# A change to a kernel

A Trainium2 kernel in raw Bass. Each change is traced through the code before it is run; then its result is given, and at the end why.

## The inputs

From the reference program:

~~~python
kernel_name = 'mk_gnn_ffn_d4_gnn_r8_9f68f3'
~~~

The reference program's inputs, by name, type and shape:

~~~text
x: float32 [2500, 256]
src: int32 [80000]
dst: int32 [80000]
L0_gnn_W_l: float32 [256, 256]
L0_gnn_W_r: float32 [256, 256]
L0_gnn_b_r: float32 [256]
L0_ffn_Wr: float32 [256, 8]
L0_ffn_br: float32 [8]
L0_ffn_W1: float32 [8, 256, 512]
L0_ffn_b1: float32 [8, 512]
L0_ffn_W2: float32 [8, 512, 256]
L0_ffn_b2: float32 [8, 256]
L0_ffn_gamma: float32 [256]
L0_ffn_beta: float32 [256]
L1_gnn_W: float32 [256, 256]
L1_gnn_b: float32 [256]
L1_gnn_gamma: float32 [256]
L1_gnn_beta: float32 [256]
L1_ffn_router_w1: float32 [256, 128]
L1_ffn_router_b1: float32 [128]
L1_ffn_router_w2: float32 [128, 6]
L1_ffn_router_b2: float32 [6]
L1_ffn_expert_w1: float32 [6, 256, 256]
L1_ffn_expert_b1: float32 [6, 256]
L1_ffn_expert_w2: float32 [6, 256, 256]
L1_ffn_expert_b2: float32 [6, 256]
L1_ffn_expert_w3: float32 [6, 256, 256]
L1_ffn_expert_b3: float32 [6, 256]
L2_gnn_W1: float32 [256, 1024]
L2_gnn_b1: float32 [1024]
L2_gnn_W2: float32 [1024, 256]
L2_gnn_b2: float32 [256]
L2_ffn_gamma: float32 [256]
L2_ffn_beta: float32 [256]
L2_ffn_Wr: float32 [256, 8]
L2_ffn_br: float32 [8]
L2_ffn_W1: float32 [8, 256, 512]
L2_ffn_b1: float32 [8, 512]
L2_ffn_W2: float32 [8, 512, 256]
L2_ffn_b2: float32 [8, 256]
L3_gnn_W: float32 [256, 64]
L3_gnn_Wl: float32 [4, 64]
L3_gnn_Wr: float32 [4, 64]
L3_gnn_b: float32 [64]
L3_ffn_Wr: float32 [256, 8]
L3_ffn_br: float32 [8]
L3_ffn_W1: float32 [8, 256, 256]
L3_ffn_b1: float32 [8, 256]
L3_ffn_g1: float32 [8, 256]
L3_ffn_be1: float32 [8, 256]
L3_ffn_m1: float32 [8, 256]
L3_ffn_v1: float32 [8, 256]
L3_ffn_W2: float32 [8, 256, 256]
L3_ffn_b2: float32 [8, 256]
L3_ffn_g2: float32 [8, 256]
L3_ffn_be2: float32 [8, 256]
L3_ffn_m2: float32 [8, 256]
L3_ffn_v2: float32 [8, 256]
L3_ffn_Wo: float32 [8, 256, 256]
L3_ffn_bo: float32 [8, 256]
~~~

## The kernel

This version passes the check below. Parts that the changes do not touch are left out, as marked.

~~~python
from contextlib import ExitStack
import concourse.bass as bass
from concourse import mybir
F32 = mybir.dt.float32
F32R = mybir.dt.float32r
F16 = mybir.dt.float16
I32 = mybir.dt.int32
ALU = mybir.AluOpType
ACT = mybir.ActivationFunctionType
AX = mybir.AxisListType
P = 128
N = 2500
# ... lines 13 to 16 left out
BLK = 512
NB = NP // BLK
TB = BLK // P
# ... lines 20 to 50 left out
    def step(self, ins):
        ins.then_inc(self.sem, 1)
        self.n = self.n + 1
# ... lines 54 to 62 left out
def phase_setup(nc, m, x, src, dst):
# ... lines 64 to 85 left out
    ):
# ... lines 87 to 120 left out
        def _(dve):
# ... lines 122 to 161 left out
            dve.sem_inc(turned_rng, 1)
# ... lines 163 to 199 left out
def stats_steps(own, dve, st, mean, var, tmp, twice):
    own.step(dve.tensor_tensor(mean, st[:, :, 1], st[:, :, 4], ALU.add))
    own.step(dve.tensor_tensor(tmp, st[:, :, 1], st[:, :, 4], ALU.subtract))
    own.join(dve.tensor_tensor(var, st[:, :, 2], st[:, :, 5], ALU.add))
    own.step(dve.tensor_scalar(mean, mean, 0.5, None, ALU.mult))
    own.step(dve.tensor_scalar(var, var, 1.0 / D, None if twice else EPS, ALU.mult, *(() if twice else (ALU.add,))))
    own.join(dve.tensor_tensor(tmp, tmp, tmp, ALU.mult))
    own.join(dve.scalar_tensor_tensor(var, tmp, 0.25, var, ALU.mult, ALU.add))
    if twice:
        own.join(dve.tensor_scalar(var, var, 1.0 + EPS, EPS * EPS, ALU.mult, ALU.add))
RSQRT_SEED = 1597463007.0
def pool_norm(own, pool, st, mean, var, tmp, rstd, off, twice=False, scale=None):
    own.step(pool.tensor_tensor(mean, st[:, :, 1], st[:, :, 4], ALU.add))
    own.step(pool.tensor_tensor(tmp, st[:, :, 1], st[:, :, 4], ALU.subtract))
    own.join(pool.tensor_tensor(var, st[:, :, 2], st[:, :, 5], ALU.add))
    own.step(pool.tensor_scalar(mean, mean, 0.5, None, ALU.mult))
# ... lines 216 to 223 left out
    own.join(pool.tensor_copy(rstd.bitcast(I32), tmp))
    for _ in range(3):
        own.join(pool.tensor_tensor(tmp, rstd, rstd, ALU.mult))
        own.join(pool.tensor_tensor(tmp, tmp, var, ALU.mult))
        own.join(pool.tensor_scalar(tmp, tmp, -0.5, 1.5, ALU.mult, ALU.add))
        own.join(pool.tensor_tensor(rstd, rstd, tmp, ALU.mult))
    if scale is not None:
        own.join(pool.tensor_tensor(rstd, rstd, scale, ALU.mult))
    own.join(pool.tensor_tensor(tmp, mean, rstd, ALU.mult))
    own.join(pool.tensor_scalar(off, tmp, -1.0, None, ALU.mult))
def prepare(nc, m, mats, all_stored, ahead):
# ... lines 235 to 265 left out
    ):
        @block.sync
        def _(sp):
# ... lines 269 to 272 left out
            sp.sem_inc(written, 1)
# ... lines 274 to 340 left out
        def _(dve):
# ... lines 342 to 347 left out
            dve.sem_inc(root, 1)
# ... lines 349 to 406 left out
def phase_counts(nc, m, mats):
    sem = nc.alloc_semaphore
    built, slot_free = sem("onehots_built"), sem("onehots_used")
    x_own, want_root, root = sem("x_stats"), sem("x_var"), sem("x_root")
# ... lines 411 to 414 left out
    with (
        nc.sbuf_tensor("x_st", [P, NT, 6], F32) as x_st,
        nc.sbuf_tensor("x_stat", [P, 3, NT], F32) as x_stat,
# ... lines 418 to 420 left out
    ):
# ... lines 422 to 427 left out
        ):
# ... lines 429 to 439 left out
            def _(dve):
# ... lines 441 to 465 left out
                mean, var, tmp = (x_stat[:, i, :] for i in range(3))
                for t in range(NT):
                    own.step(dve.bn_stats(x_st[:, t, :], m.x[:, t, :]))
                dve.wait_ge(x_own, NT)
                stats_steps(own, dve, x_st, mean, var, tmp, False)
                dve.sem_inc(want_root, 1)
# ... lines 472 to 476 left out
            def _(pe):
                regs = [pe.alloc_register(f"strip_units{i}") for i in range(GT * QS)]
                need, at, inside = unit_registers(pe, "pe")
                pe.sem_inc(slot_free, SR)
# ... lines 481 to 528 left out
            def _(act):
                act.sem_inc(low_out, 4)
                act.sem_inc(row_out, 2)
# ... lines 532 to 539 left out
                def copy_row(t, u, b, stored):
# ... lines 541 to 543 left out
                    cut = slice(b * BLK, (b + 1) * BLK)
                    act.activation(row[:, u, :, cut], tps[:, (u + b) % 2, :, :], ACT.Copy,
# ... lines 546 to 567 left out
                act.wait_ge(want_root, 1)
# ... lines 569 to 599 left out
def phase_norm(nc, m, name, src, out, outT=None, gamma=None, beta=None, scale=None, finish=None, kept=None, twice=False,
               ahead=None):
    sem = nc.alloc_semaphore
    dve_own, want_root, root, rooted, normed, ready = (
        sem(f"{name}_{s}") for s in ("dve", "want_root", "root", "rooted", "normed", "ready"))
# ... lines 605 to 608 left out
    with (
        nc.sbuf_tensor(f"{name}_st", [P, NT, 6], F32) as st,
        nc.sbuf_tensor(f"{name}_mean", [P, NT], F32) as mean,
        nc.sbuf_tensor(f"{name}_var", [P, NT], F32) as var,
        nc.sbuf_tensor(f"{name}_tmp", [P, NT], F32) as tmp,
        nc.sbuf_tensor(f"{name}_off", [P, NT], F32) as off,
# ... lines 615 to 617 left out
    ):
# ... lines 619 to 637 left out
        def _(dve):
            own = Steps(dve, dve_own)
            for t in range(NT):
                dve.bn_stats(st[:, t, :], src[:, t, :]).then_inc(dve_own, 1)
            own.n = NT
            dve.wait_ge(dve_own, NT)
            stats_steps(own, dve, st, mean[:, :], var[:, :], tmp[:, :], twice)
            dve.tensor_copy(var[:, :], var[:, :]).then_inc(want_root, 1)
# ... lines 646 to 649 left out
            if by_act:
                dve.scalar_tensor_tensor(off[:, :], mean[:, :], -1.0, tmp[:, :], ALU.mult, ALU.mult).then_inc(rooted, 1)
            for b in range(NB):
                for t in range(b * TB, (b + 1) * TB):
                    if b not in by_act:
                        dve.tensor_scalar(out[:, t, :], src[:, t, :], mean[:, t:t + 1], tmp[:, t:t + 1],
# ... lines 656 to 672 left out
        def _(act):
            act.wait_ge(want_root, 1)
# ... lines 675 to 677 left out
            for b in by_act:
                for t in range(b * TB, (b + 1) * TB):
                    act.activation(out[:, t, :], src[:, t, :], ACT.Identity, bias=off[:, t:t + 1],
# ... lines 681 to 700 left out
def phase_gather(nc, m, name, y, kind, first, row=None, w=None, w_self=None, bias=None, gamma=None, beta=None, kept=None, ahead=None, bn=None):
# ... lines 702 to 706 left out
    with (
# ... lines 708 to 713 left out
        nc.sbuf_tensor(f"{name}_st", [P, 2, NT, 6], F32) as st,
        nc.sbuf_tensor(f"{name}_stat", [P, 2, 3, NT], F32) as stat,
        nc.sbuf_tensor(f"{name}_off", [P, NT], F32) as off,
# ... lines 717 to 724 left out
    ):
# ... lines 726 to 732 left out
        want_root, root, off_made, scaled, ready, turned, turned_out, affine_in, stored = (
            sem(f"{name}_{n}") for n in ("want_root", "root", "off_made", "scaled", "ready", "turned", "turned_out",
# ... lines 735 to 787 left out
        def _(pe):
# ... lines 789 to 797 left out
            for b in range(NB):
# ... lines 799 to 840 left out
                if kind == "mean":
# ... lines 842 to 862 left out
        def _(act):
            def take_root(b, i):
                act.wait_ge(want_root, b * ROOTS + i + 1)
                var = stat[:, i, 1, b * TB:(b + 1) * TB]
                act.activation(var, var, ACT.Sqrt).then_inc(root, 1)
            def norm_part(b):
                take_root(b, 0)
                if kind == "loop":
                    act.wait_ge(off_made, b + 1)
                    for t in range(b * TB, (b + 1) * TB):
                        act.activation(m.o[:, t, :], m.o[:, t, :], ACT.Identity, bias=off[:, t:t + 1],
                                       scale=stat[:, 0, 2, t:t + 1]).then_inc(scaled, 1)
                    take_root(b, 1)
# ... lines 876 to 887 left out
            for b in range(NB):
                act.wait_ge(lin_mm, b)
                if kind == "mean":
# ... lines 891 to 897 left out
        def _(dve):
# ... lines 899 to 905 left out
            def stats(b, i, src):
                cut = slice(b * TB, (b + 1) * TB)
                for t in range(b * TB, (b + 1) * TB):
                    own.step(dve.bn_stats(st[:, i, t, :], src[:, t, :]))
                dve.wait_ge(own.sem, own.n)
                mean, var, tmp = (stat[:, i, j, cut] for j in range(3))
                stats_steps(own, dve, st[:, i, cut, :], mean, var, tmp, False)
                dve.sem_inc(want_root, 1)
                dve.wait_ge(root, b * ROOTS + i + 1)
                own.join(dve.reciprocal(tmp, var))
                return mean, tmp
            def scale_x(b, i):
                for t in range(b * TB, (b + 1) * TB):
                    dve.tensor_scalar(x_out[:, t, :], m.x[:, t, :], stat[:, i, 0, t:t + 1], stat[:, i, 2, t:t + 1],
                                      ALU.subtract, ALU.mult).then_inc(ready, 1)
            def add_to_x(b):
                v, xv = part(m.o, b), part(m.x, b)
                mean, tmp = stats(b, 0, m.o)
                dve.scalar_tensor_tensor(off[:, b * TB:(b + 1) * TB], mean, -1.0, tmp, ALU.mult, ALU.mult).then_inc(off_made, 1)
# ... lines 925 to 930 left out
            for b in range(NB):
                if kind == "keep":
                    dve.wait_ge(agg_mm, b + 1)
                    cut = slice(b * BLK, (b + 1) * BLK)
                    dve.scalar_tensor_tensor(m.xT[:, :, cut], ps[:, :, :], AGG_SCALE,
                                             m.dinv_row[:, cut].unsqueeze(1).to_broadcast([P, DK, BLK]), ALU.mult,
                                             ALU.mult).then_inc(agg_out, 1)
                    if bn is not None and b == BN_AT:
# ... lines 939 to 941 left out
                        dve.sem_inc(bn_dve, 1)
                        for i in range(2):
                            own.join(dve.tensor_scalar(v_sb[:, i, 4, :], v_sb[:, i, 4, :], 1e-3, None, ALU.add))
                        dve.sem_inc(bn_dve, 1)
# ... lines 946 to 953 left out
                        dve.sem_inc(bn_dve, 1)
                    continue
                dve.wait_ge(lin_mm, b + 1)
                for q in range(TB):
                    t = b * TB + q
                    if kind == "mean":
# ... lines 960 to 1017 left out
def phase_routed(nc, m, name, kind, EX, wr, br, widths, mats, biases, bout, func, RB, held, wr1=None, br1=None):
# ... lines 1019 to 1028 left out
    NPT = NBK * RT
# ... lines 1030 to 1051 left out
    with ExitStack() as ctx:
        sb = lambda n, shape, dt=F32: ctx.enter_context(nc.sbuf_tensor(f"{name}_{n}", shape, dt))
# ... lines 1054 to 1059 left out
        with ExitStack() as wctx:
# ... lines 1061 to 1078 left out
            with ExitStack() as rctx:
                rb = lambda n, shape, dt=F32: rctx.enter_context(nc.sbuf_tensor(f"{name}_{n}", shape, dt))
# ... lines 1081 to 1109 left out
                put, get, off = (rb(n, [P, NPT]) for n in ("put", "get", "off"))
# ... lines 1111 to 1116 left out
                with nc.Block() as block:
# ... lines 1118 to 1232 left out
                    def _(dve):
                        own = Steps(dve, dve_own)
                        asked = [0]
                        def exp():
                            dve.sem_inc(want_exp, 1)
# ... lines 1238 to 1251 left out
                        if r.late:
                            own.join(dve.tensor_tensor(s.d, s.m2, s.m1, ALU.subtract))
                            dve.sem_inc(want_exp, 1)
# ... lines 1255 to 1283 left out
                        dve.sem_inc(hot_high, 1)
                        dve.tensor_tensor(highs[:, :, 1, :], hit[:, :, :],
                                          tile_no[:, :].unsqueeze(2).to_broadcast([P, 2 * NT, NPT]), ALU.mult)
                        for u in range(2):
                            cut = slice(u * NT, (u + 1) * NT)
                            dve.tensor_tensor(lows[:, cut, :], lo_no[:, :].unsqueeze(1).to_broadcast([P, NT, P]),
                                              flat_lo[:, cut].unsqueeze(2).to_broadcast([P, NT, P]),
# ... lines 1291 to 1299 left out
                        own.join(dve.scalar_tensor_tensor(off[:, :], put[:, :], float(P), trash[:, :], ALU.is_lt, ALU.mult))
                        own.step(dve.tensor_tensor(get[:, :], get[:, :], put[:, :], ALU.add))
                        own.join(dve.scalar_tensor_tensor(off[:, :], put[:, :], -float(P), off[:, :], ALU.add, ALU.add))
                        own.step(dve.tensor_scalar(get[:, :], get[:, :], float(P), 0.0, ALU.subtract, ALU.max))
                        own.join(dve.tensor_copy(r.put_i[:, :], off[:, :]))
                        own.join(dve.tensor_copy(r.get_i[:, :], get[:, :]))
            routed_blocks(nc, m, name, r, pair_w)
def routed_blocks(nc, m, name, r, pair_w):
# ... lines 1308 to 1332 left out
    with ExitStack() as ctx:
        sb = lambda n, shape, dt=F32: ctx.enter_context(nc.sbuf_tensor(f"{name}_{n}", shape, dt))
# ... lines 1335 to 1347 left out
        with nc.Block() as block:
# ... lines 1349 to 1391 left out
            def _(pe):
                expert = {}
                def side(i, s, b, k, cut):
                    if r.held and i == NH:
                        return r.w_parts[i][s][:, ds(expert[b], 1), k, cut].rearrange("p a n -> p (a n)")
                    return r.w_parts[i][s][:, b % 2, k, cut]
# ... lines 1398 to 1406 left out
                def layer(i, b):
# ... lines 1408 to 1410 left out
                    for f in range(FT[i]):
                        if b:
                            pe.wait_ge(h_act[i], (b - 1) * FT[i] + f + 1)
                        for k in range(KT[i]):
                            for j, (a, c) in enumerate(PARTS):
                                mm = pe.matmul(h_ps[i][:, f, 0:RB], side(i, a, b, k, slice(f * P, (f + 1) * P)),
# ... lines 1417 to 1419 left out
                def last(b):
# ... lines 1421 to 1427 left out
                    for q in range(RT):
# ... lines 1429 to 1431 left out
                        for k in range(KT[NH]):
                            for j, (a, c) in enumerate(PARTS):
                                mm = pe.matmul(y_ps[:, n % 2, q % YQ, :], h_parts[-1][c][:, b % 2, k, q * P:(q + 1) * P],
                                               side(NH, a, b, k, slice(0, D)), start=(k == 0 and j == 0),
# ... lines 1436 to 1474 left out
            def _(dve):
# ... lines 1476 to 1506 left out
                for b in range(HB):
# ... lines 1508 to 1515 left out
                    dve.sem_inc(summed[b], 1)
def phase_experts(nc, m, name, EX, func, widths, mats, biases, dest, picked=False, bn=None, loaded=0, dense=None, row=None, behind=None, closing=None):
# ... lines 1518 to 1526 left out
    y_mm, y_add = (sem(f"{name}_{s}") for s in ("y_mm", "y_add"))
# ... lines 1528 to 1536 left out
    if dense:
# ... lines 1538 to 1544 left out
        want_root, root = sem(f"{name}_want_root"), sem(f"{name}_root")
    with ExitStack() as ctx:
        sb = lambda n, shape, dt=F32: ctx.enter_context(nc.sbuf_tensor(f"{name}_{n}", shape, dt))
# ... lines 1548 to 1551 left out
        h_home = o_flat if dense else m.dinv_row if behind else xT_flat
# ... lines 1553 to 1561 left out
        if picked:
            r = Mem()
            wr_sb, br_sb = sb("wr", [P, DK, RX]), sb("br", [P, RX])
            lg, wd, mean = sb("lg", [P, 1, RX]), sb("wd", [P, 1, RX]), sb("mean", [P, DK])
# ... lines 1566 to 1582 left out
        if behind:
            gamma, beta, kept, wr, br = behind
            EX_R = wr.shape[1]
            (b_loaded, st_made, p_own, p_norm, d_own, d_norm, want_root, root, scaled, turned, turned_out, rows_ready, stored,
             lgT_made, lgT_out, back_made, turned_late) = (sem(f"{name}_{s}") for s in (
                 "b_loaded", "st_made", "p_own", "p_norm", "d_own", "d_norm", "want_root", "root", "scaled", "turned",
# ... lines 1589 to 1594 left out
            st, stat = m.wd[:, :, 0:6], m.deg_part[:, :, 0:5].rearrange("p t j -> p j t")
            lgT = m.dinv_row[0:EX_R, :]
            BY_POOL = NB - 2
# ... lines 1598 to 1601 left out
        if closing:
            c_gamma, c_scale, c_ahead = closing
            (g_in, c_ahead_in, c_own, c_pool, first_st, first_norm, sum_st, sum_norm, want_root, root, c_scaled) = (
                sem(f"{name}_{s}") for s in (
                    "g_in", "ahead_in", "c_own", "c_pool", "first_st", "first_norm", "sum_st", "sum_norm", "want_root", "root",
# ... lines 1607 to 1609 left out
            BY_POOL = NB - 2
            def c_cut(lo, hi):
                cut = slice(lo * TB, hi * TB)
                return [c_st[:, cut, :]] + [c_stat[:, i, cut] for i in range(5)]
# ... lines 1614 to 1633 left out
        def load_pair(eng, e2):
            for u in range(2):
# ... lines 1636 to 1640 left out
                if isinstance(e2, int) and not picked and u < loaded:
                    eng.sem_inc(w_in[u], 16 * NL)
                elif isinstance(e2, int) and dense and u == 0:
                    for i in range(NL):
                        eng.dma_start(w_sb[i][:, u, :, :], mats[i](e)).then_inc(w_first[i], 16)
                    eng.sem_inc(w_in[u], 16 * NL)
# ... lines 1647 to 1662 left out
        def _(sp):
# ... lines 1664 to 1669 left out
            if behind:
# ... lines 1671 to 1696 left out
        def _(pool):
# ... lines 1698 to 1700 left out
            if behind:
                own = Steps(pool, p_own)
                for b in range(BY_POOL):
                    cut = slice(b * TB, (b + 1) * TB)
                    pool.wait_ge(st_made, b + 1)
                    pool_norm(own, pool, st[:, cut, :], *(stat[:, i, cut] for i in range(5)), twice=True)
                    pool.sem_inc(p_norm, 1)
# ... lines 1708 to 1712 left out
            if closing:
                own = Steps(pool, c_pool)
                for b in range(BY_POOL + 1):
                    if b < BY_POOL:
                        pool.wait_ge(first_st, b + 1)
                        pool_norm(own, pool, *c_cut(b, b + 1))
                        pool.sem_inc(first_norm, 1)
                    if b:
                        pool.wait_ge(sum_st, b)
                        pool_norm(own, pool, *c_cut(b - 1, b), scale=c_scale[:, (b - 1) * TB:b * TB])
                        pool.sem_inc(sum_norm, 1)
# ... lines 1724 to 1728 left out
        def _(pe):
# ... lines 1730 to 1758 left out
            def last(e2, v, routing=False):
# ... lines 1760 to 1766 left out
                for q in range(TB):
# ... lines 1768 to 1774 left out
                    pe.wait_ge(y_add, n * TB + (q + 1))
# ... lines 1776 to 1819 left out
            def pair(e2, more, routing=False):
                for v in range(per_pair):
                    if NH == 2:
                        layer1(e2, v)
                    if routing and v:
                        pe.wait_ge(y_add, v * TB + TB)
# ... lines 1826 to 1853 left out
            pe.sem_inc(y_mm, YC)
            if NH == 2:
                pe.sem_inc(h_mm[1], HC)
            if dense:
                turn_x(0)
                turn_x(1)
            layer0(0, 0)
            if dense:
                logits(0)
                turn_x(2)
            if pairs > 1:
                if dense:
                    pair(0, True, True)
                with pe.Fori(1 if dense else 0, pairs - 1) as e2:
                    pair(e2, True)
            pair(pairs - 1, False)
            if behind:
                def behind_turn(b):
                    if b < BY_POOL:
                        pe.wait_ge(rows_ready, b + 1)
                    else:
                        pe.wait_ge(scaled, (b + 1) * TB)
                    if b >= 2:
                        pe.wait_ge(turned_out, (b - 1) * DK)
                    for k in range(DK):
                        for q in range(TB):
                            mm = pe.transpose(turned_at(b, k)[:, q * P:(q + 1) * P], m.o[:, b * TB + q, k * P:(k + 1) * P],
                                              m.ident[:, :])
                        mm.then_inc(turned, 1)
                def behind_logits(b):
                    if b < BY_POOL:
                        pe.wait_ge(turned_out, (b + 1) * DK)
                    else:
                        pe.wait_ge(turned_late, (b - BY_POOL + 1) * DK)
                    if b >= 2:
                        pe.wait_ge(lgT_out, b - 1)
                    for k in range(DK):
                        mm = pe.matmul(y_ps[0:EX_R, b % 2, :], wr_sb[:, k, :], m.xT[:, k, b * BLK:(b + 1) * BLK],
                                       start=(k == 0), stop=(k == DK - 1))
                    mm.then_inc(lgT_made, 1)
                def behind_back(b):
                    pe.wait_ge(lgT_out, b + 1)
                    for t in range(b * TB, (b + 1) * TB):
                        mm = pe.transpose(y_ps[:, 2, t * EX_R:(t + 1) * EX_R], lgT[:, t * P:(t + 1) * P], m.ident[0:EX_R, 0:EX_R])
                    mm.then_inc(back_made, 1)
                pe.wait_ge(h_act[0], (per_pair + 1) * FT[0])
# ... lines 1900 to 1918 stand in the diff
            for i in range(NH):
                act.sem_inc(h_act[i], FT[i])
            def hidden(i, e2, v):
                u, b = v // NB, v % NB
                n = e2 * per_pair + v
                if i == NH - 1:
                    act.wait_ge(y_mm, n * TB + (YC - TB))
                else:
                    act.wait_ge(h_mm[i + 1], n * FT[i + 1] + (HC - FT[i + 1]))
                if b == 0:
                    act.wait_ge(b_in[u], (e2 + 1) * (16 * NH))
                for f in range(FT[i]):
                    act.wait_ge(h_mm[i], n * FT[i] + (f + 1 + (HC if i else 0)))
                    bias = b_sb[i][:, u, 0, f:f + 1]
                    scale = 1.0 if bn is None else b_sb[i][:, u, 1, f:f + 1]
                    act.wait_ge(h_low[i], n * FT[i] + (f + 1))
                    w = width(b)
                    act.activation(h_sb[i][:, f, 0:w], h_ps[i][:, f, 0:w], func, bias=bias, scale=scale)
                    act.activation(h_parts[i][0][:, v % 2, f, 0:w], h_ps[i][:, f, 0:w], func, bias=bias,
                                   scale=scale).then_inc(h_act[i], 1)
            def high_weights(e2, u, layers=range(NL), first=False):
                if not first:
                    act.wait_ge(w_in[u], (e2 + 1) * (16 * NL))
                for i in layers:
                    if first:
                        act.wait_ge(w_first[i], 16)
                    act.activation(w_parts[i][0][:, u, :, :], w_sb[i][:, u, :, :], ACT.Copy).then_inc(w_high[u], 1)
            def high_x(b):
                cut = slice(b * BLK, (b + 1) * BLK)
                if dense:
                    act.wait_ge(x_turned, b + 1)
                    act.activation(x_part(0, b), turned_x(b), ACT.Copy).then_inc(x_high, 1)
                    return
                act.activation(x_parts[0][:, :, cut], m.xT[:, :, cut], ACT.Copy).then_inc(x_high, 1)
            def scale_rows(b):
                if b < BY_POOL:
                    act.wait_ge(p_norm, b + 1)
                else:
                    act.wait_ge(d_norm, b - BY_POOL + 1)
                for t in range(b * TB, (b + 1) * TB):
                    act.activation(m.o[:, t, :], m.x[:, t, :], ACT.Identity, bias=stat[:, 4, t:t + 1],
                                   scale=stat[:, 3, t:t + 1]).then_inc(scaled, 1)
            def take_root(b):
                var = stat[:, 1, b * TB:(b + 1) * TB]
                act.wait_ge(want_root, b - BY_POOL + 1)
                act.activation(var, var, ACT.Sqrt).then_inc(root, 1)
# ... lines 1965 to 1970 left out
            def closing_root(i):
                var = c_cut(*((3, 4), (4, 5), (3, 5))[i])[2]
                act.wait_ge(want_root, i + 1)
# ... lines 1974 to 1978 left out
            def behind_out(b):
                act.wait_ge(lgT_made, b + 1)
                act.activation(lgT[:, b * BLK:(b + 1) * BLK], y_ps[0:EX_R, b % 2, :], ACT.Identity, bias=br_sb).then_inc(lgT_out, 1)
# ... lines 1982 to 1990 left out
            def pair(e2, more, routing=False):
                for v in range(per_pair):
# ... lines 1993 to 2010 left out
                    if behind and 0 <= v - NB - 1 < BY_POOL:
                        scale_rows(v - NB - 1)
                    if closing and 0 <= v - NB - 2 < BY_POOL - 1:
# ... lines 2014 to 2021 left out
            if picked:
                act.activation(x_parts[0][:, 1, 0:N], m.xT[:, 1, 0:N], ACT.Copy, accum_out=mean[:, 1:2]).then_inc(x_high, 1)
                act.activation(x_parts[0][:, 0, 0:N], m.xT[:, 0, 0:N], ACT.Copy).then_inc(x_high, 1)
                for i, ap in enumerate((lg[:, :, :], lg[:, :, :], r.d)):
                    act.wait_ge(want_exp, i + 1)
                    act.activation(ap, ap, ACT.Exp).then_inc(exped, 1)
                act.wait_ge(r_pe, 2)
                act.activation(w_row[0:RX, :], y_ps[0:RX, 1, D:D + P], ACT.Copy).then_inc(w_turned, 1)
            if dense:
                high_weights(0, 0, (0,), True)
                high_x(0)
                high_x(1)
                high_weights(0, 0, range(1, NL), True)
            else:
                if not picked:
                    high_x(0)
                high_weights(0, 0)
            if dense:
                act.wait_ge(r_loaded, 32)
                act.activation(wr_parts[0][:, :, :], wr_sb[:, :, :], ACT.Copy).then_inc(wr_high, 1)
            elif not picked:
                for b in range(1, NB):
                    high_x(b)
            if not dense:
                act.wait_ge(x_low, NB)
            hidden(0, 0, 0)
            if dense:
                copy_logits(0)
                high_x(2)
                tail_root(act, m, want_root, root, NT - TB, NT)
            if pairs > 1:
                if dense:
                    pair(0, True, True)
                with act.Fori(1 if dense else 0, pairs - 1) as e2:
                    pair(e2, True)
            pair(pairs - 1, False)
            if closing:
                act.wait_ge(sum_norm, BY_POOL)
                scale_sums(range((BY_POOL - 1) * TB, BY_POOL * TB))
                closing_root(1)
                closing_root(2)
                act.wait_ge(c_scaled, 1)
                scale_sums(range(BY_POOL * TB, BY_POOL * TB + TB))
            if behind:
                act.wait_ge(b_loaded, 96)
# ... lines 2067 to 2078 stand in the diff
            if not picked:
                dve.sem_inc(y_add, TB)
            for i in range(NH):
                dve.sem_inc(h_low[i], FT[i])
            own = Steps(dve, sem(f"{name}_dve"))
            if picked:
                r_own = Steps(dve, r_dve)
                asked = [0]
                def exp():
                    dve.sem_inc(want_exp, 1)
                    asked[0] += 1
                    dve.wait_ge(exped, asked[0])
                L, no = lg[:, :, :], m.expert_no[:, 0:1, 0:RX]
                r_own.join(dve.tensor_reduce(mean[:, 0:1], m.xT[:, 0, 0:N], AX.X, ALU.add))
                dve.wait_ge(x_high, 1)
                r_own.join(dve.tensor_scalar(mean[:, :], mean[:, :], 1.0 / N, None, ALU.mult))
                dve.tensor_copy(mean_w[:, :, :], mean[:, :].unsqueeze(2).to_broadcast([P, DK, P])).then_inc(mean_in, 1)
                dve.wait_ge(r_loaded, 48)
                dve.wait_ge(r_pe, 1)
                r_own.join(dve.tensor_tensor(L, y_ps[:, 0:1, D:D + RX], br_sb[:, :].unsqueeze(1), ALU.add))
                softmax_steps(r_own, dve, exp, L, r.m1, r.tmp, 1, RX)
                capacity = float(-(-N * 5 // (4 * RX)))
                r_own.join(dve.tensor_scalar(r.rest, L, float(N), None, ALU.mult))
                r_own.join(dve.reciprocal(r.rest, r.rest))
                r_own.join(dve.tensor_scalar(r.rest, r.rest, capacity, 1.0, ALU.mult, ALU.min))
                r_own.join(dve.tensor_tensor(L, L, r.rest, ALU.mult))
                softmax_steps(r_own, dve, exp, L, r.m1, r.tmp, 1, RX)
                top2_picks(r_own, dve, L, r, no, 1, RX)
                r_own.step(dve.tensor_scalar(m.picks[0:1, 0:1], r.i1[0:1, :], 8.0, None, ALU.add))
                r_own.join(dve.tensor_scalar(m.picks[0:1, 1:2], r.i2[0:1, :], 8.0, None, ALU.add))
                dve.sem_inc(picks_made, 1)
                top2_weights(r_own, dve, exp, r)
                r_own.step(dve.tensor_tensor(r.hot1, r.hot1, r.w1.unsqueeze(2).to_broadcast([P, 1, RX]), ALU.mult))
                r_own.step(dve.tensor_copy(m.pair_w[:, 0:1], r.w1))
                r_own.step(dve.tensor_copy(m.pair_w[:, 1:2], r.w2))
                r_own.join(dve.tensor_tensor(r.hot2, r.hot2, r.w2.unsqueeze(2).to_broadcast([P, 1, RX]), ALU.mult))
                dve.tensor_tensor(wd[:, :, :], r.hot1, r.hot2, ALU.add).then_inc(w_ready, 1)
                dve.wait_ge(x_high, 2)
            def x_rest(b):
                cut = slice(b * BLK, b * BLK + (width(b) if picked else BLK))
                if not picked:
                    dve.wait_ge(x_high, b + 1)
# ... lines 2121 to 2123 left out
                dve.tensor_tensor(x_parts[1][:, :, cut], m.xT[:, :, cut], x_parts[0][:, :, cut].bitcast(F32),
# ... lines 2125 to 2133 left out
            def last_stats():
                x_own = Steps(dve, x_dve)
                for t in range(NT - TB, NT):
                    x_own.step(dve.bn_stats(m.tail_st[:, t, :], m.x[:, t, :]))
                dve.wait_ge(x_dve, x_own.n)
                tail_norm(x_own, dve, m, want_root, root, NT - TB, NT)
# ... lines 2140 to 2151 left out
            else:
                if not picked:
                    x_rest(0)
                    low_weights(dve, 0, 0, 0, first_low)
                for b in range(0 if picked else 1, NB):
                    x_rest(b)
            r_own = Steps(dve, r_dve) if dense else None
            def route(i):
                lo, hi = (TB * b for b in ROUTED[i])
                L, T, at = lg[:, lo:hi, :], hi - lo, top[:, lo:hi]
                raw = y_ps[:, BACK[i], 0:T * EX].rearrange("p (t e) -> p t e", e=EX)
                wide = lambda a: a.unsqueeze(2).to_broadcast([P, T, EX])
                dve.wait_ge(logits_made, i + 1)
                r_own.join(dve.tensor_reduce(at, raw, AX.X, ALU.max))
                r_own.join(dve.tensor_tensor(L, raw, wide(at), ALU.subtract))
                dve.sem_inc(logits_read, 1)
                dve.sem_inc(want_exp, 1)
                dve.wait_ge(exped, i + 1)
                r_own.join(dve.tensor_reduce(at, L, AX.X, ALU.add))
                r_own.join(dve.reciprocal(at, at))
                dve.tensor_tensor(m.wd[:, lo:hi, :], L, wide(at), ALU.mult).then_inc(w_ready, 1)
                dve.wait_ge(w_ready, i + 1)
            def add_biases(v):
                lo, hi = mixed_tiles(v)
                dve.wait_ge(mixed, v - MIX_AT[0] + 1)
                for at in range(lo, hi, TB):
                    d = dest[:, at:at + TB, :]
                    half = D if at == lo else 0
                    ins = dve.tensor_tensor(d, y_ps[:, :, half:half + D], d, ALU.add)
                ins.then_inc(added, 1)
                dve.wait_ge(added, v - MIX_AT[0] + 1)
            if picked:
                low_weights(dve, 0, 0, 0, first_low)
                dve.wait_ge(mixed, 1)
                for b in range(NB):
                    v = dest[:, b * TB:(b + 1) * TB, :]
                    dve.tensor_tensor(v, v, y_ps[:, 2, D:2 * D].unsqueeze(1).to_broadcast([P, TB, D]), ALU.add)
                dve.sem_inc(y_add, TB)
            def low(i, e2, v):
                n = e2 * per_pair + v
                for f in range(FT[i]):
                    dve.wait_ge(h_act[i], (n + 1) * FT[i] + (f + 1))
# ... lines 2194 to 2210 stand in the diff
            def affine_rows(b):
                v = tiles(m.o, b)
                ga, be = (gb[:, i:i + 1, :].to_broadcast([P, TB, D]) for i in range(2))
                dve.wait_ge(b_loaded, 96)
                dve.wait_ge(scaled, (b + 1) * TB)
                if b >= BY_POOL:
                    dve.wait_ge(turned, (b + 1) * DK)
                n_own.join(dve.tensor_tensor(v, v, ga, ALU.mult))
                dve.tensor_tensor(v, v, be, ALU.add).then_inc(rows_ready, 1)
            def turned_late_rows(b):
                for k in range(DK):
                    dve.wait_ge(turned, b * DK + k + 1)
                    dve.tensor_scalar(m.xT[:, k, b * BLK:(b + 1) * BLK], turned_at(b, k), gT[:, 0, k:k + 1], gT[:, 1, k:k + 1],
                                      ALU.mult, ALU.add).then_inc(turned_late, 1)
            def stat_of(i, t):
                return c_stat[:, i, t:t + 1]
            def sum_rows(t):
                n_own.join(dve.scalar_tensor_tensor(m.o[:, t, :], m.o[:, t, :], stat_of(0, t), c_gb, ALU.subtract, ALU.mult))
                n_own.step(dve.scalar_tensor_tensor(m.x[:, t, :], m.o[:, t, :], stat_of(3, t), m.x[:, t, :], ALU.mult, ALU.add))
            def sum_stats(b):
                dve.wait_ge(c_own, n_own.n)
                for t in range(b * TB, (b + 1) * TB):
                    n_own.step(dve.bn_stats(c_st[:, t, :], m.x[:, t, :]))
                dve.wait_ge(c_own, n_own.n)
                dve.sem_inc(sum_st, 1)
            def closing_steps(lo, hi):
                st, mean, var, tmp, rstd, off = c_cut(lo, hi)
                stats_steps(n_own, dve, st, mean, var, tmp, False)
                dve.sem_inc(want_root, 1)
            def closing_rstd(i, lo, hi):
                st, mean, var, tmp, rstd, off = c_cut(lo, hi)
                dve.wait_ge(root, i + 1)
                n_own.join(dve.reciprocal(rstd, var))
            def closing_tile(b, q):
                t = b * TB + q
                dve.wait_ge(y_add, (NB + b) * TB + q + 1 + TB)
                n_own.step(dve.bn_stats(c_st[:, t, :], m.o[:, t, :]))
                if b == 0 and q == 0:
                    dve.wait_ge(g_in, 16)
                    dve.wait_ge(row_added, NB)
                if b and q == 0 and b <= BY_POOL:
                    dve.wait_ge(first_norm, b)
                if b:
                    sum_rows(t - TB)
            def closing_block(b):
                dve.wait_ge(c_own, n_own.n)
                dve.sem_inc(first_st, 1)
                if b == BY_POOL:
                    closing_steps(b, b + 1)
                if 1 <= b <= BY_POOL:
                    sum_stats(b - 1)
                if b == BY_POOL:
                    closing_rstd(0, b, b + 1)
                if b > BY_POOL:
                    closing_steps(b, b + 1)
                    sum_stats(b - 1)
                    closing_rstd(1, b, b + 1)
                    for q in range(TB):
                        sum_rows(b * TB + q)
                    sum_stats(b)
                    closing_steps(b - 1, b + 1)
                    st, mean, var, tmp, rstd, off = c_cut(b - 1, b + 1)
                    closing_rstd(2, b - 1, b + 1)
                    n_own.join(dve.tensor_tensor(rstd, rstd, c_scale[:, (b - 1) * TB:(b + 1) * TB], ALU.mult))
                    dve.scalar_tensor_tensor(off, mean, -1.0, rstd, ALU.mult, ALU.mult).then_inc(c_scaled, 1)
                    for t in range(b * TB, (b + 1) * TB):
                        dve.tensor_scalar(m.xn[:, t, :], m.x[:, t, :], stat_of(0, t), stat_of(3, t), ALU.subtract, ALU.mult)
            n_own = Steps(dve, d_own) if behind else Steps(dve, c_own) if closing else None
            def pair(e2, more, routing=False):
                for v in range(per_pair):
                    u, b = v // NB, v % NB
                    n = e2 * per_pair + v
                    if routing and v in MIX_AT:
                        add_biases(v)
                    if NH == 2:
                        low(1, e2, v)
                    if routing and v == 1:
                        x_rest(3)
                        x_rest(4)
                    if v + 1 < per_pair:
                        low(0, e2, v + 1)
                    elif more:
                        low(0, e2 + 1, 0)
                    if routing and v in (0, 2):
                        route(v // 2)
                    for q in range(TB):
                        t = b * TB + q
                        dve.wait_ge(y_mm, n * TB + (q + 1 + YC))
                        tokens = min(P, width(b) - q * P)
                        if picked:
                            w = m.pair_w[0:tokens, u:u + 1]
                        elif dense:
                            w = m.wd[0:tokens, t, ds(e2 * 2 + u, 1)]
                        else:
                            w = m.ones[0:tokens, 0:1]
                        dve.scalar_tensor_tensor(dest[0:tokens, t, :], y_ps[0:tokens, q, 0:D], w, dest[0:tokens, t, :], ALU.mult,
# ... lines 2307 to 2324 stand in the diff
                    n_own.join(dve.tensor_copy(m.wd[:, :, :], y_ps[:, 2, 0:NT * EX_R].rearrange("p (t e) -> p t e", e=EX_R)))
            low(0, 0, 0)
            if dense:
                x_rest(2)
                scale_x(3)
                last_stats()
                scale_x(4)
            if pairs > 1:
                if dense:
                    pair(0, True, True)
                with dve.Fori(1 if dense else 0, pairs - 1) as e2:
                    pair(e2, True)
            pair(pairs - 1, False)
def tail_norm(own, dve, m, want_root, root, lo, hi):
    mean, var, tmp, scale = (m.tail_stat[:, i, lo:hi] for i in range(4))
    stats_steps(own, dve, m.tail_st[:, lo:hi, :], mean, var, tmp, False)
    dve.sem_inc(want_root, 1)
    dve.wait_ge(root, 1)
    own.join(dve.reciprocal(scale, var))
def tail_root(act, m, want_root, root, lo, hi):
    var = m.tail_stat[:, 1, lo:hi]
    act.wait_ge(want_root, 1)
    act.activation(var, var, ACT.Sqrt).then_inc(root, 1)
def phase_attention(nc, m, b):
    H = HEADS
    GRP = 2
    IT = H // GRP * NB
    QN = NT // 4
    RING, ARING = 13, 4
    first = N - (NT - 1) * P
    CAP = EXP_TOP - 3.0
    sem = nc.alloc_semaphore
    w_in, xl_mm, xl_out, el_mm, el_out, el_kept, xl_done, own_sem, consts = (
        sem(f"att_{n}") for n in ("w_in", "xl_mm", "xl_out", "el_mm", "el_out", "el_kept", "xl_done", "dve", "consts"))
    peaks, peaks_turned, peak_diag, peak_mm, picked, placed, spare_mm, ask, told = (
        sem(f"att_{n}") for n in ("peaks", "peaks_turned", "peak_diag", "peak_mm", "picked", "placed", "spare_mm", "ask",
                                  "told"))
    weighted, high_done = sem("att_weighted"), sem("att_high")
    table_in = sem("att_table_in")
    late_made, late_high, late_low = sem("att_late_made"), sem("att_late_high"), sem("att_late_low")
    masked, used, plain_a, used_plain, evicted, acc_read, fin_done, exp_done, tail = (
        sem(f"att_{n}") for n in ("masked", "mask_used", "plain_a", "plain_used", "evicted", "acc_read", "fin",
# ... lines 2367 to 2369 left out
    want_root, root = sem("att_want_root"), sem("att_root")
    el_in = [sem(f"att_el_in{i}") for i in range(2)]
    with ExitStack() as ctx:
# ... lines 2373 to 2381 left out
        S = sb("masked", [P, RING, BLK], F32R)
# ... lines 2383 to 2404 left out
        HALF = NT // 2
# ... lines 2406 to 2416 left out
        with nc.Block() as block:
# ... lines 2418 to 2476 left out
            def _(act):
                act.activation(pen[:, 0:1], m.ones[:, 0:1], ACT.Exp).then_inc(table_in, 1)
                for c in range(NB):
                    cut = slice(c * BLK, (c + 1) * BLK)
                    act.wait_ge(xl_mm, c + 1)
                    act.activation(xlT[:, cut], ps[0:DO, c % 2, :], ACT.Copy).then_inc(xl_out, 1)
                    act.wait_ge(el_mm, c + 1)
                    act.activation(el_row[:, cut], ps[0:H, 2 + c % 2, :], ACT.Copy).then_inc(el_out, 1)
# ... lines 2485 to 2491 left out
            def _(dve):
# ... lines 2493 to 2503 left out
                for c in range(NB):
                    dve.wait_ge(xl_done, c + 1)
                    cut = slice(c * TB, (c + 1) * TB)
                    pair = ps[:, 4 + c % 2, TB * DO:TB * (DO + 2 * H)].rearrange("p (t i h) -> p t i h", i=2, h=H)
                    own.step(dve.tensor_copy(xe[:, cut, H:H + DO], ps[:, 4 + c % 2, 0:TB * DO].rearrange("p (t d) -> p t d", d=DO)))
                    own.step(dve.tensor_copy(el[:, cut, :], pair[:, :, 0, :]))
                    dve.tensor_copy(xe[:, cut, 0:H], pair[:, :, 1, :]).then_inc(placed, 1)
# ... lines 2511 to 2530 left out
                dve.sem_inc(ask, 4)
# ... lines 2532 to 2548 left out
        with nc.Block() as block:
# ... lines 2550 to 2561 left out
            def _(dve):
# ... lines 2563 to 2574 left out
                def finish(it):
# ... lines 2576 to 2591 left out
                    dve.sem_inc(acc_read, 1)
# ... lines 2593 to 2613 left out
                def late_lows(i):
                    dve.wait_ge(late_high, i + 1)
                    n, cut = 2 * GRP + i // 2, slice(i % 2 * HALF, (i % 2 + 1) * HALF)
                    dve.tensor_tensor(low_home(n)[:, cut, :], late[:, :, :], high(n)[:, cut, :].bitcast(F32),
# ... lines 2618 to 2631 left out
                def stats(lo, hi):
                    for t in range(lo, hi):
                        own.step(dve.bn_stats(m.tail_st[:, t, :], m.x[:, t, :]))
                EARLY = (NB - 1) * TB
                stats(0, 9)
                for i, _s in enumerate(finish(IT - 1)):
                    if i == 9:
                        stats(9, EARLY)
                    if i == 11:
                        dve.wait_ge(own.sem, own.n)
                        tail_norm(own, dve, m, want_root, root, 0, EARLY)
            @block.scalar
            def _(act):
# ... lines 2645 to 2700 left out
                tail_root(act, m, want_root, root, 0, (NB - 1) * TB)
# ... lines 2702 to 2733 left out
def phase_store(nc, m, out):
    stored = nc.alloc_semaphore("stored")
# ... lines 2736 to 2742 left out
def program(nc, i, out, upto=99):
# ... lines 2744 to 2747 left out
    with ExitStack() as ctx:
        def sb(name, shape, dt=F32):
            return ctx.enter_context(nc.sbuf_tensor(name, shape, dt))
        m.x = sb("x_tok", [P, NT, D])
# ... lines 2752 to 2779 left out
        m.xn_rows = nc.dram_tensor("xn_rows", (NP, D), F32, kind="Internal").ap()
# ... lines 2781 to 2807 left out
        phases = [
            lambda: phase_setup(nc, m, i["x"], i["src"], i["dst"]),
            lambda: phase_counts(nc, m, [(i["L0_gnn_W_l"], m.wl), (i["L0_gnn_W_r"], m.wr), (i["L1_gnn_W"], m.wg)]),
            lambda: phase_gather(nc, m, "g0", m.xn, "mean", first0, None, m.wl, m.wr, i["L0_gnn_b_r"]),
# ... lines 2812 to 2825 left out
            lambda: phase_experts(nc, m, "e2", 2, ACT.Gelu, [FH],
                                  mats2, [lambda e: per_partition(i["L2_gnn_b1"][e * FH:(e + 1) * FH])], m.x, loaded=2,
                                  behind=(i["L2_ffn_gamma"], i["L2_ffn_beta"], m.xn_rows, i["L2_ffn_Wr"], i["L2_ffn_br"])),
# ... lines 2829 to 2860 left out
~~~

## The check

Each version is built for the chip and then run in the instruction-level simulator with its race detector on. The run must end, and the outputs must be finite and agree with the reference within bounds. A version can fail by a data race, a semaphore race, a deadlock, NaN or inf, wrong values, a read of memory that it has not written, or a refusal by the build. The simulator fills memory that was never written with NaN and refuses most reads of bytes that still belong to an earlier tile.

## Change 1, to the kernel above

~~~diff
--- before.py
+++ after.py
@@ -1900,19 +1900,19 @@
                 pe.wait_ge(b_loaded, 96)
                 behind_turn(0)
                 behind_turn(1)
+                behind_turn(2)
                 pe.wait_ge(y_add, (per_pair + 1) * TB)
                 behind_logits(0)
-                behind_turn(2)
+                behind_turn(3)
                 behind_logits(1)
+                behind_logits(2)
+                behind_turn(4)
                 behind_back(0)
-                behind_logits(2)
-                behind_turn(3)
+                behind_logits(3)
                 behind_back(1)
+                behind_logits(4)
                 behind_back(2)
-                behind_logits(3)
-                behind_turn(4)
                 behind_back(3)
-                behind_logits(4)
                 behind_back(4)
         @block.scalar
         def _(act):
@@ -2067,12 +2067,11 @@
                 take_root(3)
                 scale_rows(3)
                 turned_rows(0)
+                take_root(4)
                 turned_rows(1)
-                take_root(4)
-                behind_out(0)
                 scale_rows(4)
                 turned_rows(2)
-                for b in range(1, NB):
+                for b in range(NB):
                     behind_out(b)
         @block.vector
         def _(dve):
@@ -2194,17 +2193,21 @@
                     w = width(v % NB)
                     dve.tensor_tensor(h_parts[i][1][:, v % 2, f, 0:w], h_sb[i][:, f, 0:w],
                                       h_parts[i][0][:, v % 2, f, 0:w].bitcast(F32), ALU.subtract).then_inc(h_low[i], 1)
+            def tile_stats(b, q):
+                t = b * TB + q
+                dve.wait_ge(y_add, (NB + b) * TB + q + 1 + TB)
+                n_own.step(dve.bn_stats(st[:, t, :], m.x[:, t, :]))
             def block_stats(b):
-                for t in range(b * TB, (b + 1) * TB):
-                    dve.wait_ge(y_add, (NB + b) * TB + t % TB + 1 + TB)
-                    n_own.step(dve.bn_stats(st[:, t, :], m.x[:, t, :]))
                 dve.wait_ge(d_own, n_own.n)
                 dve.sem_inc(st_made, 1)
+                if b >= BY_POOL:
+                    cut = slice(b * TB, (b + 1) * TB)
+                    mean, var, tmp, rstd, off = (stat[:, i, cut] for i in range(5))
+                    stats_steps(n_own, dve, st[:, cut, :], mean, var, tmp, True)
+                    dve.sem_inc(want_root, 1)
             def own_norm(b):
                 cut = slice(b * TB, (b + 1) * TB)
                 mean, var, tmp, rstd, off = (stat[:, i, cut] for i in range(5))
-                stats_steps(n_own, dve, st[:, cut, :], mean, var, tmp, True)
-                dve.sem_inc(want_root, 1)
                 dve.wait_ge(root, b - BY_POOL + 1)
                 n_own.join(dve.reciprocal(rstd, var))
                 dve.scalar_tensor_tensor(off, mean, -1.0, rstd, ALU.mult, ALU.mult).then_inc(d_norm, 1)
@@ -2307,18 +2310,21 @@
                                                  ALU.add).then_inc(y_add, 1)
                         if closing and u:
                             closing_tile(b, q)
+                        if behind and u:
+                            tile_stats(b, q)
+                            if b == NB - 1 and q == 1:
+                                affine_rows(BY_POOL - 1)
+                                own_norm(BY_POOL)
                     if closing and u:
                         closing_block(b)
                     if behind and u:
                         block_stats(b)
-                        if b == 3:
-                            own_norm(3)
-                        if 1 <= b <= BY_POOL:
+                        if 1 <= b < BY_POOL:
                             affine_rows(b - 1)
                 if behind:
                     own_norm(4)
+                    turned_late_rows(3)
                     affine_rows(3)
-                    turned_late_rows(3)
                     turned_late_rows(4)
                     affine_rows(4)
                     dve.wait_ge(back_made, NB)
~~~

### Trace

**Step 1. The hunks in order.**
- PE tail: `behind_turn(2)` moves ahead of the `y_add` wait. Turns 3 and 4, logits 2 to 4 and the backs are reordered. Touched: `turned_at`, `y_ps` banks 0, 1 and 2, `turned`, `turned_out`, `turned_late`, `lgT_made`, `lgT_out`, `back_made`.
- ACT tail: `take_root(4)` goes before `turned_rows(1)`, and `behind_out(0)` goes after `turned_rows(2)`.
- DVE helpers: `tile_stats` is new. For b >= 3 `block_stats` now runs `stats_steps` and raises `want_root`. `own_norm` keeps only the root wait, the reciprocal and the offset.
- DVE loop: statistics run per tile. `affine_rows(2)` and `own_norm(3)` move to block 4, q == 1. `turned_late_rows(3)` now precedes `affine_rows(3)`.

**Step 2. Constants.** N = 2500 with P = 128 gives NT = 20, NB = 5, TB = 4. BY_POOL = 3 and DK = 2. Phase e2 has two experts, so there is one pair with per_pair = 10, and v = 5..9 are blocks 0..4.

**Step 3. Does `tile_stats` read finished rows?** `y_add` starts at TB = 4, and each `scalar_tensor_tensor` adds one. At v = 5, q = 0 the count after the tile is 4 + 20 + 1 = 25, and the wait is `(5+0)*4+0+1+4` = 25. At v = 7, q = 2 both are 35. At v = 9, q = 3 both are 44. The tile just written has completed before `bn_stats` reads it. The later `dve.wait_ge(d_own, n_own.n)` covers all bn_stats results before `st_made` or `stats_steps`.

**Step 4. Do the moved `stats_steps` still feed the roots correctly?** For b = 3 they run at v = 8, after the `d_own` wait. With `twice` True the last operation is a `join`, so mean and var are complete when `dve.sem_inc(want_root, 1)` makes it 1. ACT's `take_root(3)` asks for 1. Block 4 raises it to 2 and `take_root(4)` asks for 2. The DVE reads var only after `root` reaches 1 or 2 respectively. Every `stat` slice belongs to one block, so Pool's work on blocks 0..2 touches other columns. The same-engine hazard that the Trainium skill's VectorE page warns of (a small statistic read stale without a semaphore) is covered: `reciprocal` is joined before `off` reads `rstd`.

**Step 5. Can the DVE stall for ever at v = 9, q = 1?** `affine_rows(2)` needs `scaled` >= 12. ACT calls `scale_rows(2)` at v = 8, since v - NB - 1 = 2. That needs `p_norm` 3, hence `st_made` 3, raised at v = 7. The unseen part of ACT's pair could hold other waits. However, the old DVE waited for root 1 at the end of v = 8, and that root also lay after ACT's whole pair. The new wait comes later in DVE order, so it withholds nothing more from ACT. PE's `last(9)` waits for `y_add` 36 + q + 1, at most 40, which is exactly the count after v = 8. So PE gets through `last(9)` and ACT gets to `take_root(3)`. `root` becomes 1, `own_norm(3)` raises `d_norm` to 1 and `scale_rows(3)` brings `scaled` to 16.

**Step 6. The remaining handshake, run by hand.**
- PE: turn 0 (`rows_ready` 1), turn 1 (2), turn 2 (3 and `turned_out` 2). `affine_rows` runs for blocks 0 and 1 at v = 6 and 7, and for block 2 at v = 9, so 3 arrives.
- ACT: `turned_rows(0)` supplies `turned_out` 2. `take_root(4)` then needs `want_root` 2, from the end of v = 9. Between q = 1 and that point the DVE waits only for `y_mm` and for its own counts.
- PE: `y_add` 44 arrives, then logits 0. Turn 3 needs `scaled` 16 and `turned_out` 4, which is `turned_rows(1)` after `take_root(4)`. `turned` becomes 8.
- DVE: `own_norm(4)` gets root 2 and makes `d_norm` 2. `turned_late_rows(3)` waits for 7 and 8 and makes `turned_late` 2.
- ACT: `scale_rows(4)` gives `scaled` 20. `turned_rows(2)` uses turn 2 and gives `turned_out` 6. `behind_out(0)` has `lgT_made` 1 already.
- PE: logits 1, then logits 2 (`turned_out` 6, `lgT_out` 1), turn 4 (`scaled` 20, `turned_out` 6), back 0, logits 3 (`turned_late` 2, `lgT_out` 2), back 1.
- DVE: `affine_rows(3)` needs `turned` 8. `turned_late_rows(4)` needs 10 and makes `turned_late` 4. PE logits 4 also needs `lgT_out` 3, and then backs 2, 3 and 4 follow.

No wait here points to something behind itself. Delaying `behind_out(0)` matters first to logits 2, which comes after turn 3, and turn 3 does not need it.

**Step 7. PSUM reuse in `y_ps`.** Logits 1 uses bank 1 while ACT may read bank 0. Logits 2 returns to bank 0 after `lgT_out` 1. Logits 3 takes bank 1 after 2, and logits 4 takes bank 0 after 3. The backs write bank 2, last read by the DVE before `y_add` 44. The single DVE read waits for `back_made` NB. The Trainium skill's PSUM page asks for guards by bank × quadrant, and these counts provide them.

**Step 8. Is turn 2 ahead of `y_add` 44 safe?** The definition of `turned_at` is left out. Its guard `turned_out >= (b-1)*DK` frees block b - 2, which fits two alternating places. Turn 2 then reuses block 0's place after `turned_out` 2, and turns 0 and 1 already preceded the `y_add` wait. Turn 3 waits for 4. Turn 4 waits for 6 and takes the place of block 2, while the DVE may still read block 3 in the other place. The only wait bypassed concerns `y_ps`, whose first tail writer, logits 0, remains behind it.

**Step 9. The swap of late rows and affine rows.** `turned_late_rows(3)` reads the transposed copy, and `affine_rows(3)` rewrites `m.o` in place. `if b >= BY_POOL: dve.wait_ge(turned, (b + 1) * DK)` still holds the rewrite until PE has read block 3 (8) or block 4 (10). `gT` is loaded, since an earlier `affine_rows` waited for `b_loaded` 96. `rows_ready` still rises in block order 0, 1, 2, 3, 4, so any store gated by a count sees the proper block; the store lines are left out.

**Step 10. Aliases.** `lgT` lies in `m.dinv_row`, which `h_home` selects for this phase. The first `behind_out` follows `lgT_made` 1, issued after `y_add` 44, and by then every DVE `low` has finished. `st` lies in `m.wd`. Its final overwrite follows `scaled` 12, which implies `p_norm` 3, so Pool has finished reading. Both orders close.

**Step 11. Weighing.** No operand form is new, and every count is reachable. The riskiest access is the early turn 2 write to a reused PSUM place, closed by `pe.wait_ge(turned_out, (b - 1) * DK)`. Next is the rewrite of `m.o` after the late turns, closed by the `turned` wait. The remaining doubt lies in the omitted `turned_at`, `turned_rows` and store lines. The forecast is that the version passes.

Verdict before the run: it passes the check (chance of passing: 90 in 100).

### Result

The version passed the check.

## Why change 1 passed

A near version failed with a data race:

~~~text
RaceCondition: Single-core race (core 0)
READ(x_tok) without proper synchronization with prior op WRITE(x_tok) which is DVE instruction #1553, but this READ is only synchronized with DVE instructions through #1552.
Prior Instruction I-19822 : DVE TensorScalarPtr wait:S[e2_y_mm]>=26 out=[dt.float32@x_tok_set:[[5120, 128], [1, 256]]] in=[dt.float32@e2_yps_set:[[2048, 128], [1, 256]], dt.float32@ones_set:[[128, 128], [1, 1]], dt.float32@x_tok_set:[[5120, 128], [1, 256]]] op0=AluOpType.mult reverse0=False op1=AluOpType.add reverse1=False apply_transpose=False is_tensor_scalar_addr=False is_scalar_tensor_tensor=True is_tensor_tensor_scan=False negate_second_output=False  update:S[e2_y_add]++1
[cut]
~~~

From that version to this one:

~~~diff
--- before.py
+++ after.py
@@ -2311,6 +2311,4 @@
                         if closing and u:
                             closing_tile(b, q)
-                    if closing and u:
-                        closing_block(b)
                         if behind and u:
                             tile_stats(b, q)
@@ -2318,4 +2316,6 @@
                                 affine_rows(BY_POOL - 1)
                                 own_norm(BY_POOL)
+                    if closing and u:
+                        closing_block(b)
                     if behind and u:
                         block_stats(b)
~~~

The weakest place is the order between each accumulation into `m.x` (the tensor `x_tok`) and its readers. In this version `tile_stats` sits in the q loop under `if behind and u:`. Its `dve.wait_ge(y_add, (NB + b) * TB + q + 1 + TB)` runs after every tile of v = 5..9. Therefore `bn_stats` and the later `st_made` follow completed writes. `st_made` then leads through Pool's `p_norm` to ACT's `scale_rows`, which reads `m.x`.

In the near version `if closing and u:` with `closing_block(b)` stood ahead of the deeper-indented `if behind and u:`, so `tile_stats` was nested under `closing`. Phase e2 passes `behind` and no `closing`, so neither `tile_stats` nor its wait was issued. Nor were the calls nested with it, `affine_rows(BY_POOL - 1)` and `own_norm(BY_POOL)`. `block_stats` still raised `st_made`, behind a `d_own` wait that no statistic had advanced.

The message names the writer: the accumulating instruction #1553, which increments `e2_y_add`, with the reader synchronised only through #1552. The reader is not named. It is likely the `scale_rows` activation, the printed reader of `m.x` on another engine.

The rule that decides comes from the message and code: a reader must be ordered after the completed write, here by a wait reaching that write's increment.

The trace in hindsight. The forecast was right. Step 3 decided it: its counts of 25, 35 and 44 recount correctly, and it names the wait that the near version lost. Step 11 ranks the early turn 2 as the riskiest access, whereas the near run points at the `m.x` order of step 3. Steps 8 and 9 rested in part on the omitted `turned_at`, `turned_rows` and store lines. Step 2's single pair is inferred from two experts. The pass settles those doubts for the simulator only; behaviour on a chip is not run.

To carry over. When a per-tile statistics call carries the only wait on the accumulation before it, check which `if` and which loop enclose the call after the move, and that this branch is taken in the phase whose later signal publishes those rows.
